# Moving two of the PV accumulation adds from GpSimd instructions to accumulating DMAs

A Trainium2 kernel in raw Bass, reviewed for correctness before it was run.

## The reference

~~~python
import numpy as np
import jax
import jax.numpy as jnp
def _softmax(x, axis=-1):
    return jax.nn.softmax(x, axis=axis)
def _gelu(x):
    return jax.nn.gelu(x, approximate=True)
def _silu(x):
    return jax.nn.silu(x)
def _sigmoid(x):
    return jax.nn.sigmoid(x)
def _layernorm(x, axis=-1, eps=1e-05):
    m = jnp.mean(x, axis=axis, keepdims=True)
    v = jnp.var(x, axis=axis, keepdims=True)
    return (x - m) / jnp.sqrt(v + eps)
def _scatter_add(tgt, idx, src, axis=0):
    return tgt.at[idx].add(src)
def _segment_sum(src, seg, n):
    return jax.ops.segment_sum(src, seg, n)
kernel_name = 'mk_adaln_d1_jaxref_r4_8d4f0b'
def setup_inputs(seed: int=0):
    np.random.seed(seed)
    _w = jnp.asarray
    def _L0_attn_setup():
        import jax, jax.numpy as jnp
        import numpy as np
        import math
        B, L, D, H = (2, 512, 256, 16)
        def _log_sparse_mask(L):
            m = np.zeros((L, L), dtype=bool)
            for i in range(L):
                for k in range(int(math.log2(i + 1)) + 1):
                    j = i - 2 ** k
                    if j >= 0:
                        m[i, j] = True
                m[i, i] = True
            return m
        key = jax.random.key(seed)
        ks = jax.random.split(key, 9)
        s = 0.02
        return {'x': jax.random.normal(ks[0], (B, L, D), dtype=jnp.float32), 'Wq': jax.random.normal(ks[1], (D, D), dtype=jnp.float32) * s, 'bq': jnp.zeros((D,), dtype=jnp.float32), 'Wk': jax.random.normal(ks[2], (D, D), dtype=jnp.float32) * s, 'bk': jnp.zeros((D,), dtype=jnp.float32), 'Wv': jax.random.normal(ks[3], (D, D), dtype=jnp.float32) * s, 'bv': jnp.zeros((D,), dtype=jnp.float32), 'Wo': jax.random.normal(ks[4], (D, D), dtype=jnp.float32) * s, 'bo': jnp.zeros((D,), dtype=jnp.float32)}
    _L0_attn_in = _L0_attn_setup()
    def _L0_ffn_setup():
        import jax, jax.numpy as jnp
        import numpy as np
        BLOCK_SIZE = 32
        FP6_E2M3_MAX = 7.5
        def _build_fp6_e2m3_grid():
            vals = set()
            for bits in range(64):
                s = bits >> 5 & 1
                e = bits >> 3 & 3
                m = bits & 7
                v = m / 8.0 if e == 0 else (1.0 + m / 8.0) * 2.0 ** (e - 1)
                vals.add(-v if s else v)
            return np.array(sorted(vals), dtype=np.float32)
        _GRID = jnp.asarray(_build_fp6_e2m3_grid())
        def _nearest_on_grid(x, grid):
            idx = jnp.clip(jnp.searchsorted(grid, x), 0, grid.shape[0] - 1)
            idx_lo = jnp.maximum(idx - 1, 0)
            v_hi = grid[idx]
            v_lo = grid[idx_lo]
            return jnp.where(jnp.abs(x - v_lo) <= jnp.abs(x - v_hi), v_lo, v_hi)
        def _mx_quantize(t, eps=1e-30):
            rows, K = t.shape
            blocks = t.reshape(rows, K // BLOCK_SIZE, BLOCK_SIZE)
            scales = jnp.maximum(jnp.max(jnp.abs(blocks), axis=-1) / FP6_E2M3_MAX, eps)
            q = _nearest_on_grid(blocks / scales[..., None], _GRID)
            return (q, scales)
        key = jax.random.key(seed)
        k1, k2, k3 = jax.random.split(key, 3)
        x = jax.random.normal(k1, (8, 2048, 256), dtype=jnp.float32)
        weight = jax.random.normal(k2, (256, 256), dtype=jnp.float32) * 0.02
        bias = jax.random.normal(k3, (256,), dtype=jnp.float32) * 0.02
        return {'x': x, 'weight': weight, 'bias': bias}
    _L0_ffn_in = _L0_ffn_setup()
    _L0_c = _w((lambda *s: np.random.randn(*s).astype(np.float32) * 0.05)(8, 256))
    _L0_wmod = _w((lambda *s: np.random.randn(*s).astype(np.float32) * 0.05)(256, 6 * 256) * 256 ** (-0.5))
    _d = {'L0_attn_x': _L0_attn_in['x'], 'L0_attn_Wq': _L0_attn_in['Wq'], 'L0_attn_bq': _L0_attn_in['bq'], 'L0_attn_Wk': _L0_attn_in['Wk'], 'L0_attn_bk': _L0_attn_in['bk'], 'L0_attn_Wv': _L0_attn_in['Wv'], 'L0_attn_bv': _L0_attn_in['bv'], 'L0_attn_Wo': _L0_attn_in['Wo'], 'L0_attn_bo': _L0_attn_in['bo'], 'L0_ffn_weight': _L0_ffn_in['weight'], 'L0_ffn_bias': _L0_ffn_in['bias'], 'L0_c': _L0_c, 'L0_wmod': _L0_wmod}
    _x0 = _d['L0_attn_x']
    _d['L0_attn_x'] = jax.random.normal(jax.random.fold_in(jax.random.key(seed), 1), (8, 512, 256), dtype=_x0.dtype)
    del _x0
    return _d
def reference(L0_attn_x, L0_attn_Wq, L0_attn_bq, L0_attn_Wk, L0_attn_bk, L0_attn_Wv, L0_attn_bv, L0_attn_Wo, L0_attn_bo, L0_ffn_weight, L0_ffn_bias, L0_c, L0_wmod):
    def _L0_attn_ref(x, Wq, bq, Wk, bk, Wv, bv, Wo, bo):
        import jax, jax.numpy as jnp
        import numpy as np
        import math
        B, L, D, H = (2, 512, 256, 16)
        def _log_sparse_mask(L):
            m = np.zeros((L, L), dtype=bool)
            for i in range(L):
                for k in range(int(math.log2(i + 1)) + 1):
                    j = i - 2 ** k
                    if j >= 0:
                        m[i, j] = True
                m[i, i] = True
            return m
        Bx, Lx, Dx = x.shape
        dh = Dx // H
        scale = math.sqrt(dh)
        mask = jnp.asarray(_log_sparse_mask(Lx))
        q = (x @ Wq.T + bq).reshape(Bx, Lx, H, dh)
        k = (x @ Wk.T + bk).reshape(Bx, Lx, H, dh)
        v = (x @ Wv.T + bv).reshape(Bx, Lx, H, dh)
        raw = jnp.einsum('blhd,bmhd->bhlm', q, k)
        scores = jnp.where(mask, raw, 0.0) / scale
        attn = jax.nn.softmax(scores, axis=-1)
        out = jnp.einsum('bhlm,bmhd->blhd', attn, v).reshape(Bx, Lx, Dx)
        return out @ Wo.T + bo
    def _L0_ffn_ref(x, weight, bias):
        import jax, jax.numpy as jnp
        import numpy as np
        BLOCK_SIZE = 32
        FP6_E2M3_MAX = 7.5
        def _build_fp6_e2m3_grid():
            vals = set()
            for bits in range(64):
                s = bits >> 5 & 1
                e = bits >> 3 & 3
                m = bits & 7
                v = m / 8.0 if e == 0 else (1.0 + m / 8.0) * 2.0 ** (e - 1)
                vals.add(-v if s else v)
            return np.array(sorted(vals), dtype=np.float32)
        _GRID = jnp.asarray(_build_fp6_e2m3_grid())
        def _nearest_on_grid(x, grid):
            idx = jnp.clip(jnp.searchsorted(grid, x), 0, grid.shape[0] - 1)
            idx_lo = jnp.maximum(idx - 1, 0)
            v_hi = grid[idx]
            v_lo = grid[idx_lo]
            return jnp.where(jnp.abs(x - v_lo) <= jnp.abs(x - v_hi), v_lo, v_hi)
        def _mx_quantize(t, eps=1e-30):
            rows, K = t.shape
            blocks = t.reshape(rows, K // BLOCK_SIZE, BLOCK_SIZE)
            scales = jnp.maximum(jnp.max(jnp.abs(blocks), axis=-1) / FP6_E2M3_MAX, eps)
            q = _nearest_on_grid(blocks / scales[..., None], _GRID)
            return (q, scales)
        batch_shape = x.shape[:-1]
        in_features = x.shape[-1]
        x2 = x.astype(jnp.float32).reshape(-1, in_features)
        w2 = weight.astype(jnp.float32)
        xq, xs = _mx_quantize(x2)
        wq, ws = _mx_quantize(w2)
        xd = (xq * xs[..., None]).reshape(x2.shape)
        wd = (wq * ws[..., None]).reshape(w2.shape)
        out = xd @ wd.T + bias
        return out.reshape(*batch_shape, -1)
    x = L0_attn_x
    mod = (_silu(L0_c) @ L0_wmod).reshape(L0_c.shape[0], 6, 1, -1)
    sa, ca, ga, sb, cb, gb = (mod[:, 0], mod[:, 1], mod[:, 2], mod[:, 3], mod[:, 4], mod[:, 5])
    ga = (2 * (ga >= 0) - 1) * jnp.maximum(jnp.abs(ga), 0.25)
    gb = (2 * (gb >= 0) - 1) * jnp.maximum(jnp.abs(gb), 0.25)
    h = _layernorm(x, axis=-1) * (1 + ca) + sa
    x = x + ga * _L0_attn_ref(h, L0_attn_Wq, L0_attn_bq, L0_attn_Wk, L0_attn_bk, L0_attn_Wv, L0_attn_bv, L0_attn_Wo, L0_attn_bo)
    h = _layernorm(x, axis=-1) * (1 + cb) + sb
    x = x + gb * _L0_ffn_ref(h, L0_ffn_weight, L0_ffn_bias)
    return x
_drawn_inputs = setup_inputs
def setup_inputs(seed=0):
    import zlib
    import numpy as np
    out = dict(_drawn_inputs(seed))
    spreads = {'L0_attn_bq': (0.0, 0.8),
     'L0_attn_bk': (0.0, 0.8),
     'L0_attn_bv': (0.0, 0.8),
     'L0_attn_bo': (0.0, 0.33)}
    factors = {'L0_attn_Wq': 8.0,
     'L0_attn_Wk': 8.0,
     'L0_attn_Wv': 8.0,
     'L0_attn_Wo': 7.093,
     'L0_ffn_bias': 8.0}
    for name, (base, spread) in spreads.items():
        noise = np.random.default_rng([zlib.crc32(name.encode()), seed]).standard_normal(out[name].shape)
        drawn = base * np.exp(spread * noise) if base else spread * noise
        out[name] = jnp.asarray(drawn.astype(out[name].dtype))
    for name, factor in factors.items():
        out[name] = (out[name] * factor).astype(out[name].dtype)
    return out
~~~

## The kernel before

This version passed the check below.

Parts that the change does not touch are left out, as marked.

~~~python
from contextlib import ExitStack
import concourse.bass as bass
from concourse import mybir
ALU = mybir.AluOpType
ACT = mybir.ActivationFunctionType
F32 = mybir.dt.float32
F32R = mybir.dt.float32r
BF16 = mybir.dt.bfloat16
F8 = mybir.dt.float8e4
AX_X = mybir.AxisListType.X
P = 128
HEADS = 16
LN_EPS = 1e-5
BLOCK = 32
FP6_MAX = 7.5
MX_EPS = 1e-30
TO_E4M3 = 64.0
TIE_DOWN = -(2.0 ** -21) / TO_E4M3
def adaln_block(nc, x, wq, bq, wk, bk, wv, bv, wo, bo, wf, bf, cond, wmod, out):
    B, L, D = x.shape
    NT = L // P
    NC = D // P
    DH = D // HEADS
    HC = HEADS // NC
    INV_SCALE = 1.0 / float(DH) ** 0.5
    NB = D // BLOCK
    MODS = wmod.shape[1] // D
    assert P % DH == 0 and L == 512 and D == 256
    OFFS = [0]
    while 2 * max(OFFS[-1], 1) < L or OFFS[-1] == 0:
        OFFS.append(max(1, 2 * OFFS[-1]))
    NO = len(OFFS)
    assert NO == 10
    SLOT = [2 * (n % 4) + n // 4 for n in range(8)] + [8, 10]
    NS = 11
    REST = NS
    SLOTS = NS + 1
    SCOL = 192
    CHUNKS = SLOTS // 4
    ORDER = [0, 1, 2, REST] + list(range(3, NO))
    NORD = len(ORDER)
    REST_AT = ORDER.index(REST)
    SETS = [[0, 1, 2, 3], [4, 5, 6, 7], [8, 9]]
    A, BB, RING = 0, 1, 2
    NRING = 4
    MERGE = NO
    ADDS = [1, 2, 3, 4, 5, 6, MERGE, 7, 8, 9]
    INTO_A = [2, 4, 6, 7, 8, 9, MERGE]
    NADD = len(ADDS)
    LAST_POOL = [2, 3, 4, 5]
    LAST_DVE = [1, 6, 7, 8, 9]
    GA, GB, CB, SB = range(4)
    NROWS = 4
    NSPLIT = 3
    NX1 = 3
    rows_dram = nc.dram_tensor("mod_rows", [B, NROWS, D], F32, kind="Internal")
    cols_dram = nc.dram_tensor("mod_cols", [B, P, 2 * NC], F32, kind="Internal")
    bias_dram = nc.dram_tensor("gated_biases", [B, NSPLIT, 2, D], BF16, kind="Internal")
    bq_dram = nc.dram_tensor("q_bias_rows", [1, NSPLIT, D], BF16, kind="Internal")
    with ExitStack() as ctx:
        def sb(name, shape, dt=F32):
            return ctx.enter_context(nc.sbuf_tensor(name, shape, dt))
        def sem(name):
            return ctx.enter_context(nc.semaphore(name))
        ps01, ps23, ps45, ps67 = (ctx.enter_context(nc.psum_tensor(f"ps{i}", [P, 2, 512], F32)) for i in range(4))
        ident = sb("ident", [P, P])
        sel_sum = sb("sel_sum", [P, 2, NC, 32])
        sel_bc = sb("sel_bc", [P, 4, NC, P], F32R)
        tie = sb("tie", [P, 1])
        minus_half = sb("minus_half", [P, NT])
        ones3 = sb("ones3", [NSPLIT, L], BF16)
        w_raw = sb("w_raw", [P, 5, NC, D])
        wT = sb("wT", [P, 5, NC, D])
        bias_rows = sb("bias_rows", [2 * NC, P])
        bias_cols = sb("bias_cols", [P, 2 * NC])
        bq_split = sb("bq_split", [1, NSPLIT, D], BF16)
        bias_q = sb("bias_q", [NSPLIT, D], BF16)
        wf_amax = sb("wf_amax", [P, NC * NB])
        wf_scale = sb("wf_scale", [P, NC * NB])
        wf_inv = sb("wf_inv", [P, NC * NB])
        wf_q = sb("wf_q", [P, NC * D], F8)
        siluT = sb("siluT", [P, NC, B])
        pv_buf = sb("pv_buf", [P, RING + NRING, NC, L])
        wmod_sb = pv_buf[:, 0:3, :, :].rearrange("p a c l -> p (a c l)").rearrange("p (k n) -> p k n", k=NC)
        mod = pv_buf[0:B, 3:5, :, :].rearrange("p a c l -> p (a c l)")[:, 0:MODS * D].rearrange("b (m n) -> b m n", n=D)
        split8 = sb("split8", [B, NSPLIT, 2, D], BF16)
        bias_att = sb("bias_att", [NSPLIT, D], BF16)
# ... lines 88 to 107 left out
        mean2, diff2 = (sb(nm, [P, NT]) for nm in ("mean2", "diff2"))
        prod = sb("prod", [P, NO, NC, L])
        s_sb = sb("s_sb", [P, L])
        s2_sb = sb("s2_sb", [64, L])
# ... lines 112 to 164 left out
        s_bffn = sem("ffn_bias_loaded")
        s_xres = sem("x_res_loaded")
        s_out = sem("out_stored")
        s_ln1 = sem("layer_norm1_act_step")
        s_var1 = sem("layer_norm1_variance_ready")
        s_rs1 = sem("layer_norm1_pool_step")
        s_ln2 = sem("layer_norm2_act_step")
        s_ln2d = sem("layer_norm2_dve_step")
        s_var2 = sem("layer_norm2_variance_ready")
        s_rs2 = sem("layer_norm2_pool_step")
        s_xnorm = sem("x_norm_ready")
        s_hTp = sem("hT_in_psum")
        s_hT = sem("hT_ready")
        s_q = sem("q_in_psum")
        s_kp = sem("k_in_psum")
        s_k = sem("k_ready")
        s_vp = sem("v_in_psum")
        s_v = sem("v_ready")
        s_prod = sem("qk_products_ready")
        s_sp = sem("scores_in_psum")
        s_s = sem("scores_ready")
        s_T = sem("scores_by_token")
        s_sm = sem("softmax_dve_step")
        s_max = sem("max_ready")
        s_em = sem("exp_of_max_ready")
        s_d = sem("scores_less_max")
        s_e = sem("exps_ready")
        s_w = sem("weights_normalised")
        s_hi = sem("weights_high_part")
        s_lo = sem("weights_split")
        s_wrp = sem("weight_rows_in_psum")
        s_wr = sem("weight_rows_ready")
        s_bc = sem("weights_broadcast")
        s_acc0 = sem("acc_started")
        s_pv = sem("pv_product_done")
        s_add = sem("pv_pool_added")
        s_addl = sem("pv_last_dve_added")
        s_wog = sem("wo_gated")
        s_wfg = sem("wf_gated")
        s_yp = sem("y_in_psum")
        s_x1 = sem("x1_ready")
        s_post = sem("post_dve_step")
        s_x1n = sem("x1_norm_ready")
        s_mod = sem("x1_norm_scaled")
        s_h2 = sem("h2_ready")
        s_z = sem("zq_ready")
        s_q8 = sem("q8_ready")
        s_xd = sem("xd_ready")
        s_xdTp = sem("xdT_in_psum")
        s_xdT = sem("xdT_ready")
        s_ffp = sem("ffn_in_psum")
        s_outb = sem("out_ready")
        CONST_SUM = 6 + 4 * NC
        CONST_BC = CONST_SUM + 3
        CONST_ALL = CONST_BC + NO - 1
        SETUP_COLS, SETUP_MOD, SETUP_ROWS, SETUP_WF = 6, 7, 14, 20
        NBQ, NGATED = 5, 5
        NLN1, NRS1, NLN2, NLN2D, NRS2 = 3, 2, 3, 3, 2
        NPOST = 3
        NSM = 5
        TILE = [(t // 2, (t % 2) * D) for t in range(NT)]
        LAST = B - 1
        STEPS = range(-3, B + 3)
        def has(i):
            return 0 <= i < B
        def upto(i):
            return min(max(i, 0), B)
        def by_token(ps):
            return ps[:, :, :].rearrange("p k (t c) -> p (k t) c", c=D)
        def over(small, n):
            return small.unsqueeze(2).broadcast_to([small.shape[0], small.shape[1], n])
        def ring(n):
            return pv_buf[:, RING + (n - 1) % NRING]
        def adds_before(b, n):
            return NADD * b + ADDS.index(n) + 1
        def last_adds(n):
            return NADD * LAST + LAST_POOL.index(n) + 1
        def modulate(engine, ops, b):
            engine.wait_ge(s_rowm, 16 * b + 16)
            engine.wait_ge(s_x1n, b + 1)
            ops.tensor_tensor(x1_norm[:, :, :], x1_norm[:, :, :], rows_mod[:, 0:1, :].broadcast_to([P, NT, D]),
                              ALU.mult).then_inc(s_mod, 1)
            engine.wait_ge(s_mod, b + 1)
            if b > 0:
                engine.wait_ge(s_z, b)
            ops.tensor_tensor(h2[:, :, :], x1_norm[:, :, :], rows_mod[:, 1:2, :].broadcast_to([P, NT, D]),
                              ALU.add).then_inc(s_h2, 1)
        block = ctx.enter_context(nc.Block())
        @block.sync
        def _(sp):
            def tokens(ap):
                return ap.rearrange("(t p) c -> p t c", p=P)
            sp.dma_start(cond_sb[:, :], cond).then_inc(s_cond, 16)
            sp.dma_start(bq_row[:, :], bq.rearrange("(o c) -> o c", o=1)).then_inc(s_bqrow, 16)
            for i, bias in enumerate((bk, bv)):
                sp.dma_start(bias_rows[NC * i:NC * i + NC, :], bias.rearrange("(c p) -> c p", p=P)).then_inc(s_small, 16)
            wmod_v = wmod.rearrange("(k p) n -> p k n", p=P)
            n_cols = 2 * D
            sp.dma_start(wmod_sb[:, :, 0:n_cols], wmod_v[:, :, 0:n_cols]).then_inc(s_wmod[0], 16)
            sp.dma_start(x_in[:, :, :], tokens(x[0])).then_inc(s_xin, 16)
            def weight(i):
                v = (wq, wk, wv, wo, wf)[i]
                sp.dma_start(w_raw[:, i, :, :], v.rearrange("(c p) k -> p c k", p=P)).then_inc(s_w_in[i], 16)
            for i in (1, 0, 2):
                weight(i)
            sp.dma_start(wmod_sb[:, :, n_cols:], wmod_v[:, :, n_cols:]).then_inc(s_wmod[1], 16)
            sp.wait_ge(s_bqs, NBQ)
            sp.dma_start(bq_dram.ap(), bq_split[:, :, :]).then_inc(s_bqout, 16)
            weight(3)
            weight(4)
            sp.dma_start(brow[:, 0, :], bo.partition_broadcast(B)).then_inc(s_brow, 16)
            sp.dma_start(brow[:, 1, :], bf.partition_broadcast(B)).then_inc(s_brow, 16)
# ... lines 277 to 350 left out
            sp.wait_ge(s_out, 16 * B)
        @block.gpsimd
        def _(pool):
            nc.gpsimd.memset(ident[:, :], 0.0).then_inc(s_const, 1)
            pool.wait_ge(s_const, 1)
            nc.gpsimd.affine_select(out=ident[:, :], in_=ident[:, :], compare_op=ALU.not_equal, fill=1.0, base=0,
                                    pattern=[[-1, P]], channel_multiplier=1).then_inc(s_const, 1)
            nc.gpsimd.memset(tie[:, :], TIE_DOWN).then_inc(s_const, 1)
            nc.gpsimd.memset(minus_half[:, :], -0.5).then_inc(s_const, 1)
            nc.gpsimd.memset(sel_sum[:, :, :, :], 1.0).then_inc(s_const, 1)
            nc.gpsimd.memset(ones3[:, :], 1.0).then_inc(s_const, 1)
            pool.wait_ge(s_const, 6)
            n = 6
            for half_ in range(2):
                for c in range(NC):
                    base = 16 * half_ + HC * c
                    v = sel_sum[:, half_, c, :]
                    nc.gpsimd.affine_select(out=v, in_=v, compare_op=ALU.is_ge, fill=0.0, base=DH * base,
                                            pattern=[[-DH, 32]], channel_multiplier=1).then_inc(s_const, 1)
                    n += 1
                    pool.wait_ge(s_const, n)
                    nc.gpsimd.affine_select(out=v, in_=v, compare_op=ALU.is_ge, fill=0.0, base=DH - 1 - DH * base,
                                            pattern=[[DH, 32]], channel_multiplier=-1).then_inc(s_const, 1)
                    n += 1
            assert n == CONST_SUM
            nc.gpsimd.memset(sel_bc_f[:, :, :, :], 0.0).then_inc(s_const, 1)
            for part in range(2):
                pool.wait_ge(s_const, CONST_SUM + 1 + part)
                v = sel_bc_f[:, :, :, :].rearrange("p s c (g k) -> p s (c g) k", k=DH)
                nc.gpsimd.affine_select(out=v, in_=v, compare_op=ALU.not_equal, fill=1.0, base=-16 * part,
                                        pattern=[[-32, 4], [-1, HEADS], [0, DH]],
                                        channel_multiplier=1).then_inc(s_const, 1)
            for n in range(1, NO):
                nc.gpsimd.memset(prod[:, n, :, 0:OFFS[n]], 0.0).then_inc(s_const, 1)
            def split_gated_biases():
                pool.wait_ge(s_cset, SETUP_ROWS)
                nc.gpsimd.tensor_copy(split8[:, 0], gated8[:, :, :]).then_inc(s_split, 1)
                pool.wait_ge(s_split, 1)
                nc.gpsimd.tensor_tensor(rest8[:, :, :], gated8[:, :, :], split8[:, 0], ALU.subtract).then_inc(s_split, 1)
                pool.wait_ge(s_split, 2)
                nc.gpsimd.tensor_copy(split8[:, 1], rest8[:, :, :]).then_inc(s_split, 1)
                pool.wait_ge(s_split, 3)
                nc.gpsimd.tensor_tensor(rest8[:, :, :], rest8[:, :, :], split8[:, 1], ALU.subtract).then_inc(s_split, 1)
                pool.wait_ge(s_split, 4)
                nc.gpsimd.tensor_copy(split8[:, 2], rest8[:, :, :]).then_inc(s_split, 1)
            def gate_projection(b):
                pool.wait_ge(s_rowga, 16 * b + 16)
                if b == 0:
                    pool.wait_ge(s_wTe, 4)
                else:
                    pool.wait_ge(s_yp, b)
                nc.gpsimd.tensor_tensor(wo_g[:, :, :], wT[:, 3, :, :],
                                        row_ga[:, :, :].broadcast_to([P, NC, D]), ALU.mult).then_inc(s_wog, 1)
            def gate_ffn(b):
                pool.wait_ge(s_rowgb, 16 * b + 16)
                if b == 0:
                    pool.wait_ge(s_wTe, 5)
                else:
                    pool.wait_ge(s_ffp, 2 * b)
                nc.gpsimd.tensor_tensor(wf_g[:, :, :], wT[:, 4, :, :],
                                        row_gb[:, :, :].broadcast_to([P, NC, D]), ALU.mult).then_inc(s_wfg, 1)
            def rstd_before(b):
                pool.wait_ge(s_var1, b + 1)
                if b > 0:
                    pool.wait_ge(s_xnorm, b)
                nc.gpsimd.tensor_tensor(rstd1[:, :], var1[:, :], minus_half[:, :], ALU.pow).then_inc(s_rs1, 1)
                pool.wait_ge(s_rs1, NRS1 * b + 1)
                nc.gpsimd.tensor_tensor(shift1[:, :], negmean1[:, :], rstd1[:, :], ALU.mult).then_inc(s_rs1, 1)
            def rstd_after(b):
                pool.wait_ge(s_var2, b + 1)
                nc.gpsimd.tensor_tensor(rstd2[:, :], var2[:, :], minus_half[:, :], ALU.pow).then_inc(s_rs2, 1)
                pool.wait_ge(s_rs2, NRS2 * b + 1)
                nc.gpsimd.tensor_tensor(shift2[:, :], negmean2[:, :], rstd2[:, :], ALU.mult).then_inc(s_rs2, 1)
            def add(b, n):
                i = ADDS.index(n)
                to_a = n in INTO_A
                o = 0 if n == MERGE else OFFS[n]
                if n != MERGE:
                    pool.wait_ge(s_pv, NO * b + n + 1)
                if to_a:
                    pool.wait_ge(s_acc0, b + 1)
                if i:
                    pool.wait_ge(s_add, NADD * b + i)
                dst = pv_buf[:, A if to_a else BB, :, o:L]
                src = pv_buf[:, BB] if n == MERGE else ring(n)
                nc.gpsimd.tensor_tensor(dst, dst, src[:, :, o:L], ALU.add).then_inc(s_add, 1)
            def add_last(n):
                pool.wait_ge(s_pv, NO * LAST + n + 1)
                if n == LAST_POOL[0]:
                    pool.wait_ge(s_acc0, LAST + 1)
                else:
                    pool.wait_ge(s_add, last_adds(n) - 1)
                o = OFFS[n]
                dst = pv_buf[:, A, :, o:L]
                nc.gpsimd.tensor_tensor(dst, dst, ring(n)[:, :, o:L], ALU.add).then_inc(s_add, 1)
            for b in STEPS:
                if b == 0:
                    split_gated_biases()
                if has(b - 2) and b - 2 != LAST:
                    modulate(pool, nc.gpsimd, b - 2)
                if has(b - 3):
                    gate_ffn(b - 3)
                if has(b):
                    gate_projection(b)
                if has(b + 3):
                    rstd_before(b + 3)
                if has(b) and b != LAST:
                    for n in ADDS[0:3]:
                        add(b, n)
                    if has(b - 1):
                        rstd_after(b - 1)
                    for n in ADDS[3:]:
                        add(b, n)
                if b == LAST:
                    rstd_after(b - 1)
                    for n in LAST_POOL:
                        add_last(n)
                if b - 1 == LAST:
                    rstd_after(LAST)
        @block.tensor
        def _(pe):
            pe.wait_ge(s_const, 3)
            pe.wait_ge(s_cset, 3)
            for k in range(NC):
                mm = nc.tensor.transpose(ps23[:, 0, B * k:B * k + B], silu[:, P * k:P * k + P], ident[0:B, 0:B])
            mm.then_inc(s_pset, 1)
            def modulation(dst, j):
                for k in range(NC):
                    mm = nc.tensor.matmul(dst, siluT[:, k, :], wmod_sb[:, k, 512 * j:512 * j + 512],
                                          start=(k == 0), stop=(k == NC - 1))
                return mm
            pe.wait_ge(s_aset, 2)
            pe.wait_ge(s_wmod[0], 16)
            modulation(ps45[0:B, 0, :], 0).then_inc(s_pset, 1)
            pe.wait_ge(s_cset, 5)
            for j in range(2 * NC):
                mm = nc.tensor.transpose(ps23[:, 1, B * j:B * j + B], mod[:, j // NC, P * (j % NC):P * (j % NC) + P],
                                         ident[0:B, 0:B])
            pe.wait_ge(s_small, 32)
            mm = nc.tensor.transpose(ps23[:, 1, 64:64 + 2 * NC], bias_rows[:, :], ident[0:2 * NC, 0:2 * NC])
            mm.then_inc(s_pset, 1)
            def weight_transposes(i):
                if i < 4:
                    pe.wait_ge(s_w_in[i], 16)
                if i == 3:
                    pe.wait_ge(s_wTe, 3)
                if i == 4:
                    pe.wait_ge(s_cset, SETUP_WF)
                    pe.wait_ge(s_pv, NO)
                ps = (ps01, ps67, ps45, ps45, ps45)[i]
                for k in range(NC):
# ... lines 502 to 512 left out
            def h_transposes(b):
                pe.wait_ge(s_xnorm, b + 1)
                if b == 0:
                    pe.wait_ge(s_cset, SETUP_COLS)
                else:
                    pe.wait_ge(s_v, 2 * b)
                for t in range(NT):
# ... lines 520 to 532 left out
            def q_rows(b):
                if b == 0:
                    pe.wait_ge(s_bq, 16)
                    pe.wait_ge(s_const, 6)
                else:
                    pe.wait_ge(s_prod, NO * b)
                for j in range(NC):
                    nc.tensor.matmul(ps01[:, j, :], bias_q[:, P * j:P * j + P], ones3[:, :], start=True, stop=False)
# ... lines 541 to 544 left out
            def v_rows(b, j):
                if b == 0:
                    pe.wait_ge(s_k, NC)
                else:
                    pe.wait_ge(s_wr, CHUNKS * (b - 1) + (3, 2)[j])
                for k in range(NC):
# ... lines 551 to 553 left out
            def head_sums(b, which):
                pe.wait_ge(s_prod, NO * b + max(SETS[which]) + 1)
                if which == 0:
                    pe.wait_ge(s_k, NC * upto(b + 2))
# ... lines 558 to 570 left out
            def scores_by_token(b):
                pe.wait_ge(s_s, 2 * b + 2)
                if b == 0:
                    pe.wait_ge(s_cset, SETUP_MOD)
                else:
                    pe.wait_ge(s_pv, NO * (b - 1) + NO - 1)
                for t in range(NT):
                    col = SCOL * (t % 2)
# ... lines 579 to 596 left out
            def broadcast(b, k):
                s = REST if ORDER[k] == REST else SLOT[ORDER[k]]
                ps = (ps45, ps67)[k % 2]
                if k == 0:
                    if b == 0:
                        pe.wait_ge(s_selbc, 1)
                        pe.wait_ge(s_wTe, 4)
                    else:
                        pe.wait_ge(s_pv, NO * b)
                    if b == 1:
                        pe.wait_ge(s_wTe, 5)
# ... lines 608 to 611 left out
                if k >= 2:
                    if ORDER[k - 2] == REST:
                        pe.wait_ge(s_acc0, b + 1)
                    else:
                        pe.wait_ge(s_pv, NO * b + ORDER[k - 2] + 1)
                pe.wait_ge(s_wr, CHUNKS * b + s // 4 + 1)
                for c in range(NC):
# ... lines 619 to 621 left out
            def project(b):
                pe.wait_ge(s_batt, 16 * b + 16)
                if has(b + 1):
                    pe.wait_ge(s_d, b + 2)
                else:
                    pe.wait_ge(s_pv, NO * b + NO - 1)
                for k2 in range(2):
                    nc.tensor.matmul(ps67[:, k2, :].rearrange("p (t c) -> p t c", c=D), ones3[:, 0:P],
                                     bias_att[:, :].unsqueeze(1).broadcast_to([NSPLIT, 2, D]), start=True, stop=False)
                pe.wait_ge(s_wog, b + 1)
                def add_up(part, last):
                    for t in range(NT):
                        k2, col = TILE[t]
                        for k in range(NC):
                            mm = nc.tensor.matmul(ps67[:, k2, col:col + D], pv_buf[:, part, k, P * t:P * t + P],
                                                  wo_g[:, k, :], start=False,
                                                  stop=last and t % 2 == 1 and k == NC - 1)
                    return mm
                if b == LAST:
                    pe.wait_ge(s_add, last_adds(LAST_POOL[-1]))
                    add_up(A, False)
                    pe.wait_ge(s_addl, len(LAST_DVE))
                    mm = add_up(BB, True)
                else:
                    pe.wait_ge(s_add, NADD * (b + 1))
                    mm = add_up(A, True)
                mm.then_inc(s_yp, 1)
            def xd_transposes(b):
                pe.wait_ge(s_xd, b + 1)
                pe.wait_ge(s_pv, NO * upto(b + 3))
                for t in range(NT):
                    for c in range(NC):
                        mm = nc.tensor.transpose(ps45[:, c, P * t:P * t + P], xd[:, t, P * c:P * c + P], ident[:, :])
                mm.then_inc(s_xdTp, 1)
            def ffn(b, half_):
                if half_ == 0:
# ... lines 658 to 661 left out
                    if b > 0:
                        pe.wait_ge(s_outb, 2 * b)
                else:
                    pe.wait_ge(s_outb, 2 * b + 1)
                nc.tensor.matmul(ps23[:, 0, :].rearrange("p (t c) -> p t c", c=D), ones3[:, 0:P],
# ... lines 667 to 735 left out
        def _(act):
# ... lines 737 to 795 left out
            def h_modulated(b):
                act.wait_ge(s_hTp, b + 1)
                if b == 0:
                    act.wait_ge(s_cset, SETUP_COLS)
                    mod_cols = cols8[:, 0, :]
                else:
                    act.wait_ge(s_cols, 16 * b)
                    mod_cols = cols
# ... lines 804 to 807 left out
            def evacuate_k(b, j):
                act.wait_ge(s_kp, NC * b + j + 1)
                if b > 1:
                    act.wait_ge(s_prod, NO * (b - 1))
                nc.scalar.activation(kT[:, b % 2, j, :], ps23[:, j, :], ACT.Identity,
                                     bias=bias_cols[:, j:j + 1]).then_inc(s_k, 1)
            def evacuate_v(b):
                if b > 1:
                    act.wait_ge(s_pv, NO * (b - 1))
                    act.wait_ge(s_acc0, b - 1)
                for i, c in enumerate((1, 0)):
                    act.wait_ge(s_vp, NC * b + i + 1)
# ... lines 820 to 829 left out
            def start_acc(b):
# ... lines 831 to 834 left out
                for c in range(NC):
                    ins = nc.scalar.activation(pv_buf[:, A, c, :], ps67[:, c, :], ACT.Copy,
                                               scale=v_sum[:, b % 2, c:c + 1])
                ins.then_inc(s_acc0, 1)
            for b in STEPS:
                main, pre, ahead, norm1 = has(b), has(b + 1), has(b + 2), has(b + 3)
# ... lines 841 to 906 left out
        def _(dve):
            def chain(s, per, b):
                k = [0]
                def link(ins):
                    k[0] += 1
                    ins.then_inc(s, 1)
                    dve.wait_ge(s, per * b + k[0])
                return link, k
            link, k = chain(s_bqs, 0, 0)
            dve.wait_ge(s_bqrow, 16)
# ... lines 917 to 923 left out
            dve.wait_ge(s_aset, 1)
            link(nc.vector.tensor_scalar(cond_e[:, :], cond_e[:, :], 1.0, None, ALU.add))
            link(nc.vector.reciprocal(cond_r[:, :], cond_e[:, :]))
            link(nc.vector.tensor_tensor(silu[:, :], cond_sb[:, :], cond_r[:, :], ALU.mult))
            dve.wait_ge(s_pset, 2)
            mod_flat = mod[:, :, :].rearrange("b m n -> b (m n)")
            link(nc.vector.tensor_copy(mod_flat[:, 0:2 * D], ps45[0:B, 0, :]))
            link(nc.vector.tensor_scalar(mod[:, 1, :], mod[:, 1, :], 1.0, None, ALU.add))
            dve.wait_ge(s_pset, 3)
            nc.vector.tensor_copy(bias_cols[:, :], ps23[:, 1, 64:64 + 2 * NC])
            link(nc.vector.tensor_copy(cols8[:, :, :], ps23[:, 1, 0:2 * NC * B].rearrange("p (j b) -> p b j", b=B)))
            assert k[0] == SETUP_COLS
            def setup_rows():
# ... lines 937 to 941 left out
                for i, m in enumerate((2, 5)):
                    nc.vector.tensor_scalar(sgn[:, i, :], mod[:, m, :], 0.0, 2.0, ALU.is_ge, ALU.mult)
                    link(nc.vector.tensor_scalar(mag[:, i, :], mod[:, m, :], -1.0, None, ALU.mult))
                    link(nc.vector.scalar_tensor_tensor(out=mag[:, i, :], in0=mod[:, m, :], scalar=0.25,
                                                        in1=mag[:, i, :], op0=ALU.max, op1=ALU.max))
                nc.vector.tensor_scalar(rows8[:, CB, :], mod[:, 4, :], 1.0, None, ALU.add)
                link(nc.vector.tensor_copy(rows8[:, SB, :], mod[:, 3, :]))
                link(nc.vector.scalar_tensor_tensor(out=rows8[:, GA:GB + 1, :], in0=sgn[:, :, :], scalar=-1.0,
                                                    in1=mag[:, :, :], op0=ALU.add, op1=ALU.mult))
                dve.wait_ge(s_brow, 32)
                link(nc.vector.tensor_tensor(gated8[:, :, :], rows8[:, GA:GB + 1, :], brow[:, :, :], ALU.mult))
                assert k[0] == SETUP_ROWS
            def setup_ffn_weight():
# ... lines 955 to 965 left out
                link(nc.vector.tensor_scalar(wf_q[:, :], w_raw[:, 4, :, :].rearrange("p c k -> p (c k)"), TIE_DOWN,
                                             None, ALU.add, saturate=False))
                link(nc.vector.tensor_tensor(wf_b, wf_qb, over(wf_scale[:, :], BLOCK), ALU.mult))
                assert k[0] == SETUP_WF
            def last_variance():
# ... lines 971 to 975 left out
                dve.wait_ge(s_rs2, NRS2 * LAST)
                nc.vector.tensor_tensor(mean2[:, :], stats2[:, :, 1], stats2[:, :, 4], ALU.add)
                nc.vector.tensor_tensor(diff2[:, :], stats2[:, :, 1], stats2[:, :, 4], ALU.subtract)
                link(nc.vector.tensor_tensor(var2[:, :], stats2[:, :, 2], stats2[:, :, 5], ALU.add))
                nc.vector.tensor_scalar(negmean2[:, :], mean2[:, :], -0.5, None, ALU.mult)
                nc.vector.tensor_scalar(var2[:, :], var2[:, :], 1.0 / D, LN_EPS, ALU.mult, ALU.add)
                link(nc.vector.scalar_tensor_tensor(out=diff2[:, :], in0=diff2[:, :], scalar=0.25, in1=diff2[:, :],
                                                    op0=ALU.mult, op1=ALU.mult))
                nc.vector.tensor_tensor(var2[:, :], var2[:, :], diff2[:, :], ALU.add).then_inc(s_var2, 1)
                assert k[0] == NLN2D
            def qk_product(b, n):
                if n == 0:
                    dve.wait_ge(s_q, b + 1)
                    dve.wait_ge(s_k, NC * (b + 1))
                    if b > 0:
                        dve.wait_ge(s_sp, 2 * b)
                o = OFFS[n]
                nc.vector.tensor_tensor(prod[:, n, :, o:L], ps01[:, :, o:L], kT[:, b % 2, :, 0:L - o],
                                        ALU.mult).then_inc(s_prod, 1)
            def residual(b):
                dve.wait_ge(s_yp, b + 1)
                dve.wait_ge(s_xres, 16 * b + 16)
                nc.vector.tensor_tensor(x1[:, b % NX1], by_token(ps67), x_res[:, :, :], ALU.add).then_inc(s_x1, 1)
            def block_maxima(b):
                link, k = chain(s_post, NPOST, b)
# ... lines 1001 to 1019 left out
            def result(b, half_):
# ... lines 1021 to 1024 left out
                nc.vector.tensor_tensor(outb[:, t, :], ps23[:, 0, :].rearrange("p (t c) -> p t c", c=D),
                                        x1[:, b % NX1, t, :], ALU.add).then_inc(s_outb, 1)
            def scores_view(k2, order):
                v = ps67[:, k2, 0:2 * SCOL].rearrange("p (t s h) -> p t s h", t=2, h=HEADS)[:, :, 0:NS, :]
                return v.rearrange(f"p t s h -> {order}")
            def softmax_max(b):
                link, k = chain(s_sm, NSM, b)
# ... lines 1032 to 1043 left out
            def per_head(v, n):
                return v[:, :, :].unsqueeze(2).broadcast_to([P, NT, n, HEADS])
            def softmax_weights(b):
                link, k = chain(s_sm, NSM, b)
                k[0] = 1
                dve.wait_ge(s_em, b + 1)
                dve.wait_ge(s_e, b + 1)
                link(nc.vector.tensor_tensor(w[:, :, 0:NS, :], e[:, :, :, :], per_head(em, NS), ALU.subtract))
                link(nc.vector.tensor_reduce(z_sum[:, :, :], w[:, :, 0:NS, :].rearrange("p t s h -> p t h s"), AX_X,
                                             ALU.add))
                link(nc.vector.scalar_tensor_tensor(out=z_all[:, :, :], in0=em[:, :, :], scalar=float(L),
                                                    in1=z_sum[:, :, :], op0=ALU.mult, op1=ALU.add))
                link(nc.vector.reciprocal(z_inv[:, :, :], z_all[:, :, :]))
                nc.vector.tensor_tensor(w[:, :, REST, :], em[:, :, :], z_inv[:, :, :], ALU.mult)
                nc.vector.tensor_tensor(w[:, :, 0:NS, :], w[:, :, 0:NS, :], per_head(z_inv, NS),
                                        ALU.mult).then_inc(s_w, 1)
                assert k[0] == NSM
            def softmax_low(b):
                dve.wait_ge(s_hi, b + 1)
                nc.vector.tensor_tensor(w_split[:, :, :, 1, :], w[:, :, :, :],
                                        w_split[:, :, :, 0, :].bitcast(F32), ALU.subtract).then_inc(s_lo, 1)
            def pv_product(b, n):
                o = OFFS[n]
                k = ORDER.index(n)
                ps = (ps45, ps67)[k % 2]
                dve.wait_ge(s_bc, NORD * b + k + 1)
                if n == 0:
                    dve.wait_ge(s_v, 2 * b + 2)
                    if b > 0:
                        dve.wait_ge(s_add, adds_before(b - 1, MERGE))
                    dst = pv_buf[:, BB]
                else:
                    if n == 1 and b > 0:
                        dve.wait_ge(s_add, NADD * b)
                    if n > NRING:
                        if b == LAST:
                            if n - NRING in LAST_DVE:
                                dve.wait_ge(s_addl, LAST_DVE.index(n - NRING) + 1)
                            else:
                                dve.wait_ge(s_add, last_adds(n - NRING))
                        else:
                            dve.wait_ge(s_add, adds_before(b, n - NRING))
                    dst = ring(n)
                nc.vector.tensor_tensor(dst[:, :, o:L], ps[:, :, o:L], vT[:, b % 2, :, 0:L - o],
                                        ALU.mult).then_inc(s_pv, 1)
            def add_last(n):
                o = OFFS[n]
                i = LAST_DVE.index(n)
                dve.wait_ge(s_pv, NO * LAST + n + 1)
                if i:
                    dve.wait_ge(s_addl, i)
                dst = pv_buf[:, BB, :, o:L]
                nc.vector.tensor_tensor(dst, dst, ring(n)[:, :, o:L], ALU.add).then_inc(s_addl, 1)
            for b in STEPS:
                main, pre = has(b), has(b + 1)
                def qk(*ns):
                    if pre:
                        for n in ns:
                            qk_product(b + 1, n)
                def pv(n):
                    if main:
                        pv_product(b, n)
                        if b == LAST and n - 1 in LAST_DVE:
                            add_last(n - 1)
                if main:
                    softmax_max(b)
                if has(b - 3):
                    dequantise(b - 3)
                if b == 1:
                    setup_ffn_weight()
                if main:
                    softmax_weights(b)
                qk(0)
                if main:
                    softmax_low(b)
                qk(1)
                if has(b - 1):
# ... lines 1121 to 1157 left out
_INS = ["L0_attn_x", "L0_attn_Wq", "L0_attn_bq", "L0_attn_Wk", "L0_attn_bk", "L0_attn_Wv", "L0_attn_bv", "L0_attn_Wo",
        "L0_attn_bo", "L0_ffn_weight", "L0_ffn_bias", "L0_c", "L0_wmod"]
def kernel(**inputs):
# ... lines 1161 to 1165 left out
    for name in _INS:
        a = np.ascontiguousarray(inputs[name])
        arrays[f"in_{name}"] = a
        args.append(nc.dram_tensor(f"in_{name}", a.shape, mybir.dt.from_np(a.dtype), kind="ExternalInput").ap())
    out = nc.dram_tensor("out_x", arrays["in_L0_attn_x"].shape, F32, kind="ExternalOutput").ap()
    adaln_block(nc, *args, out)
    r = run_bass_kernel_spmd(nc, [arrays], core_ids=[0])
    return r.results[0]["out_x"]
~~~

## The change

For every batch but the last, the ten PV terms are summed into the accumulators `A` and `BB`, and until now GpSimd did every one of these additions. The change hands terms 2 and 4 to accumulating DMAs issued from the GpSimd queue, term 2 into `A` and term 4 into `BB`, so that the Pool cores have two large elementwise adds fewer per batch. Term 5 moves to `A`, the Pool list shrinks to eight adds, and a new semaphore `s_addd` tells Pool and VectorE when a DMA add has landed. The last batch keeps its split between Pool and VectorE.

~~~diff
--- before.py
+++ after.py
@@ -43,10 +43,11 @@
     SETS = [[0, 1, 2, 3], [4, 5, 6, 7], [8, 9]]
     A, BB, RING = 0, 1, 2
     NRING = 4
     MERGE = NO
-    ADDS = [1, 2, 3, 4, 5, 6, MERGE, 7, 8, 9]
-    INTO_A = [2, 4, 6, 7, 8, 9, MERGE]
+    ADDS = [1, 3, 5, 6, MERGE, 7, 8, 9]
+    DMA_ADDS = [2, 4]
+    INTO_A = [2, 5, 6, 7, 8, 9, MERGE]
     NADD = len(ADDS)
     LAST_POOL = [2, 3, 4, 5]
     LAST_DVE = [1, 6, 7, 8, 9]
     GA, GB, CB, SB = range(4)
@@ -197,8 +198,9 @@
         s_bc = sem("weights_broadcast")
         s_acc0 = sem("acc_started")
         s_pv = sem("pv_product_done")
         s_add = sem("pv_pool_added")
+        s_addd = sem("pv_dma_added")
         s_addl = sem("pv_last_dve_added")
         s_wog = sem("wo_gated")
         s_wfg = sem("wf_gated")
         s_yp = sem("y_in_psum")
@@ -236,8 +238,10 @@
         def ring(n):
             return pv_buf[:, RING + (n - 1) % NRING]
         def adds_before(b, n):
             return NADD * b + ADDS.index(n) + 1
+        def dma_adds(b, n):
+            return 16 * (len(DMA_ADDS) * b + DMA_ADDS.index(n) + 1)
         def last_adds(n):
             return NADD * LAST + LAST_POOL.index(n) + 1
         def modulate(engine, ops, b):
             engine.wait_ge(s_rowm, 16 * b + 16)
@@ -426,15 +430,26 @@
                 to_a = n in INTO_A
                 o = 0 if n == MERGE else OFFS[n]
                 if n != MERGE:
                     pool.wait_ge(s_pv, NO * b + n + 1)
-                if to_a:
-                    pool.wait_ge(s_acc0, b + 1)
+                if n == 5:
+                    pool.wait_ge(s_addd, dma_adds(b, 2))
+                if n == MERGE:
+                    pool.wait_ge(s_addd, dma_adds(b, 4))
                 if i:
                     pool.wait_ge(s_add, NADD * b + i)
                 dst = pv_buf[:, A if to_a else BB, :, o:L]
                 src = pv_buf[:, BB] if n == MERGE else ring(n)
                 nc.gpsimd.tensor_tensor(dst, dst, src[:, :, o:L], ALU.add).then_inc(s_add, 1)
+            def dma_add(b, n):
+                pool.wait_ge(s_pv, NO * b + n + 1)
+                if n == 2:
+                    pool.wait_ge(s_acc0, b + 1)
+                else:
+                    pool.wait_ge(s_add, adds_before(b, 3))
+                o = OFFS[n]
+                nc.gpsimd.dma_start(pv_buf[:, A if n in INTO_A else BB, :, o:L], ring(n)[:, :, o:L],
+                                    accum_op=ALU.add).then_inc(s_addd, 16)
             def add_last(n):
                 pool.wait_ge(s_pv, NO * LAST + n + 1)
                 if n == LAST_POOL[0]:
                     pool.wait_ge(s_acc0, LAST + 1)
@@ -454,13 +469,15 @@
                     gate_projection(b)
                 if has(b + 3):
                     rstd_before(b + 3)
                 if has(b) and b != LAST:
-                    for n in ADDS[0:3]:
-                        add(b, n)
+                    add(b, 1)
+                    dma_add(b, 2)
+                    add(b, 3)
+                    dma_add(b, 4)
                     if has(b - 1):
                         rstd_after(b - 1)
-                    for n in ADDS[3:]:
+                    for n in ADDS[2:]:
                         add(b, n)
                 if b == LAST:
                     rstd_after(b - 1)
                     for n in LAST_POOL:
@@ -1080,8 +1097,10 @@
                             if n - NRING in LAST_DVE:
                                 dve.wait_ge(s_addl, LAST_DVE.index(n - NRING) + 1)
                             else:
                                 dve.wait_ge(s_add, last_adds(n - NRING))
+                        elif n - NRING in DMA_ADDS:
+                            dve.wait_ge(s_addd, dma_adds(b, n - NRING))
                         else:
                             dve.wait_ge(s_add, adds_before(b, n - NRING))
                     dst = ring(n)
                 nc.vector.tensor_tensor(dst[:, :, o:L], ps[:, :, o:L], vT[:, b % 2, :, 0:L - o],
~~~

## The check

The check is the build for the chip, then a run in the instruction-level simulator with its race detector on. The run must end, and the outputs must be finite and agree with the reference within bounds. The ways it can end:

A. it passes
B. a data race: two accesses to the same memory (SBUF, PSUM or DRAM) that nothing orders, a PSUM bank conflict among them
C. a semaphore race: a wait that different increments can meet, or an increment or clear that is not ordered with a wait and can change what the wait sees
D. deadlock or hang: instructions wait on each other for ever, whether the build finds the cycle, the simulator stops, or the run times out
E. NaN or inf turns up in an output or on the way
F. wrong values: finite, but they differ from the reference by more than the check allows
G. a read of memory that was never written or still holds another tile's data, or an access out of bounds
H. the build refuses the kernel: no space, an operand or instruction that the hardware rules do not allow, or a check of the builder such as low-precision accumulation
I. the chip stops the program with an error

## The review, before the run

The riskiest part is the new semaphore, because both DMAs of a batch increment it and one of its thresholds lies between them.

**`s_addd` counts.** `dma_adds(b, 2)` is 16(2b+1) and `dma_adds(b, 4)` is 16(2b+2). For b = 0 these are 16 and 32. Pool issues `add(b, 1)`, `dma_add(b, 2)`, `add(b, 3)`, `dma_add(b, 4)`.

The second DMA is gated by `s_pv >= NO*b + 5` and by `pool.wait_ge(s_add, adds_before(b, 3))`. Neither needs the first DMA to have finished. Product 4 writes a different ring slot, and add 3 touches only `BB` and ring slot 2. The first product that waits for DMA 2 is product 6, which comes later. Both DMAs may therefore be in flight together on one semaphore.

Two waits use the middle threshold. One is `if n == 5: pool.wait_ge(s_addd, dma_adds(b, 2))`. The other is product 6 on VectorE, `dve.wait_ge(s_addd, dma_adds(b, n - NRING))`. For b = 0 each waits for 16 while up to 32 increments can arrive in any mix. Nine engines of DMA 2 plus seven of DMA 4 reach 16.

The Trainium skill, "DMA: Bandwidth & Descriptors", says that two in-flight DMAs sharing a semaphore can meet the earlier wait too soon, and that one queue does not order completions. Add 5 would then read and write `A` under DMA 2's read-modify-write. Product 6 would overwrite ring slot 1 while DMA 2 still reads it.

Elsewhere the kernel avoids this shape. `s_w_in[i]` and `s_wmod[0]`/`s_wmod[1]` are separate where waits are separate, and `s_small` and `s_brow` are waited for only at their full 32.

**Upper threshold.** MERGE and product 8 wait for 16(2b+2), which needs every increment of both DMAs. The next batch's DMA 2 is issued after MERGE on Pool and needs a later product, so it cannot help meet that wait. Safe.

**`s_add` counts.** `ADDS` has eight entries. Pool calls adds 1 and 3, then `ADDS[2:]`, which is six, so the total matches `NADD = 8`. `adds_before` gives 8b+1, 8b+2 and 8b+3 for terms 1, 3 and 5, matching program order. `last_adds` starts from 8·LAST. Safe.

**Buffer `A`.** `start_acc` writes it and Pool waits for `s_acc0` before issuing DMA 2. Dropping that wait from `add` is covered by the DMA chain, provided the middle wait really means DMA 2.

**Buffer `BB`.** Product 0, then adds 1 and 3, then DMA 4 after add 3, then MERGE after the full count. Safe. The next batch's product 0 waits for MERGE.

**Ring slots.** Terms 2 and 6 share slot 1, and terms 4 and 8 share slot 3. Slots 0 and 2 stay on `s_add`. Product 1 of the next batch waits for all eight adds. Apart from slot 1's middle threshold these are safe.

**Last batch.** The `b == LAST` branch comes before the new `elif`, so it never waits on `s_addd`.

**Deadlock.** `dma_add(b, 4)` now precedes `rstd_after(b - 1)`, so Pool waits for product 4 before that step. The broadcast for product 4 needs `s_acc0`, `s_pv` and weight rows already needed for `REST`. No visible cycle, though the omitted engine orders are not fully checkable.

**Legality, shapes and numerics.** Accumulation is on the GpSimd queue, which is required. Both sides are fp32, with rows of 510 and 504 elements at equal extents, and neither is PSUM. Moving term 5 to `A` and term 4 to `BB` changes only the summation order. Every element read was written earlier.

The place that deserves least trust is the 16(2b+1) wait on `s_addd`. A checker that treats same-queue DMA completions as ordered would let it through; otherwise it should be reported as an ambiguous wait before any data access.

A 22%, B 7%, C 61%, D 3%, E 0.5%, F 2.5%, G 0.5%, H 3%, I 0.5%.

Forecast: C.

## The result

The version failed with a semaphore race.

~~~text
SemaphoreRace: DVE (I-2847) waits for semaphore $164 pv_dma_added >= 16, which can be met by Pool (I-291) (incremented it to 16) and also by Pool (I-297) (incremented it to 32): on hardware the wait may pass after either.
~~~

## The repair

A later version passed the same check. Against the failing version:

~~~diff
--- before.py
+++ after.py
@@ -193,19 +193,19 @@
         s_w = sem("weights_normalised")
         s_hi = sem("weights_high_part")
         s_lo = sem("weights_split")
         s_wrp = sem("weight_rows_in_psum")
         s_wr = sem("weight_rows_ready")
         s_bc = sem("weights_broadcast")
         s_acc0 = sem("acc_started")
         s_pv = sem("pv_product_done")
         s_add = sem("pv_pool_added")
-        s_addd = sem("pv_dma_added")
+        s_addd = {n: sem(f"pv_dma_added_{n}") for n in DMA_ADDS}
         s_addl = sem("pv_last_dve_added")
         s_wog = sem("wo_gated")
         s_wfg = sem("wf_gated")
         s_yp = sem("y_in_psum")
         s_x1 = sem("x1_ready")
         s_post = sem("post_dve_step")
         s_x1n = sem("x1_norm_ready")
         s_mod = sem("x1_norm_scaled")
         s_h2 = sem("h2_ready")
@@ -233,20 +233,18 @@
             return min(max(i, 0), B)
         def by_token(ps):
             return ps[:, :, :].rearrange("p k (t c) -> p (k t) c", c=D)
         def over(small, n):
             return small.unsqueeze(2).broadcast_to([small.shape[0], small.shape[1], n])
         def ring(n):
             return pv_buf[:, RING + (n - 1) % NRING]
         def adds_before(b, n):
             return NADD * b + ADDS.index(n) + 1
-        def dma_adds(b, n):
-            return 16 * (len(DMA_ADDS) * b + DMA_ADDS.index(n) + 1)
         def last_adds(n):
             return NADD * LAST + LAST_POOL.index(n) + 1
         def modulate(engine, ops, b):
             engine.wait_ge(s_rowm, 16 * b + 16)
             engine.wait_ge(s_x1n, b + 1)
             ops.tensor_tensor(x1_norm[:, :, :], x1_norm[:, :, :], rows_mod[:, 0:1, :].broadcast_to([P, NT, D]),
                               ALU.mult).then_inc(s_mod, 1)
             engine.wait_ge(s_mod, b + 1)
             if b > 0:
@@ -426,35 +424,35 @@
                 pool.wait_ge(s_rs2, NRS2 * b + 1)
                 nc.gpsimd.tensor_tensor(shift2[:, :], negmean2[:, :], rstd2[:, :], ALU.mult).then_inc(s_rs2, 1)
             def add(b, n):
                 i = ADDS.index(n)
                 to_a = n in INTO_A
                 o = 0 if n == MERGE else OFFS[n]
                 if n != MERGE:
                     pool.wait_ge(s_pv, NO * b + n + 1)
                 if n == 5:
-                    pool.wait_ge(s_addd, dma_adds(b, 2))
+                    pool.wait_ge(s_addd[2], 16 * b + 16)
                 if n == MERGE:
-                    pool.wait_ge(s_addd, dma_adds(b, 4))
+                    pool.wait_ge(s_addd[4], 16 * b + 16)
                 if i:
                     pool.wait_ge(s_add, NADD * b + i)
                 dst = pv_buf[:, A if to_a else BB, :, o:L]
                 src = pv_buf[:, BB] if n == MERGE else ring(n)
                 nc.gpsimd.tensor_tensor(dst, dst, src[:, :, o:L], ALU.add).then_inc(s_add, 1)
             def dma_add(b, n):
                 pool.wait_ge(s_pv, NO * b + n + 1)
                 if n == 2:
                     pool.wait_ge(s_acc0, b + 1)
                 else:
                     pool.wait_ge(s_add, adds_before(b, 3))
                 o = OFFS[n]
                 nc.gpsimd.dma_start(pv_buf[:, A if n in INTO_A else BB, :, o:L], ring(n)[:, :, o:L],
-                                    accum_op=ALU.add).then_inc(s_addd, 16)
+                                    accum_op=ALU.add).then_inc(s_addd[n], 16)
             def add_last(n):
                 pool.wait_ge(s_pv, NO * LAST + n + 1)
                 if n == LAST_POOL[0]:
                     pool.wait_ge(s_acc0, LAST + 1)
                 else:
                     pool.wait_ge(s_add, last_adds(n) - 1)
                 o = OFFS[n]
                 dst = pv_buf[:, A, :, o:L]
                 nc.gpsimd.tensor_tensor(dst, dst, ring(n)[:, :, o:L], ALU.add).then_inc(s_add, 1)
@@ -1093,19 +1091,19 @@
                     if n == 1 and b > 0:
                         dve.wait_ge(s_add, NADD * b)
                     if n > NRING:
                         if b == LAST:
                             if n - NRING in LAST_DVE:
                                 dve.wait_ge(s_addl, LAST_DVE.index(n - NRING) + 1)
                             else:
                                 dve.wait_ge(s_add, last_adds(n - NRING))
                         elif n - NRING in DMA_ADDS:
-                            dve.wait_ge(s_addd, dma_adds(b, n - NRING))
+                            dve.wait_ge(s_addd[n - NRING], 16 * b + 16)
                         else:
                             dve.wait_ge(s_add, adds_before(b, n - NRING))
                     dst = ring(n)
                 nc.vector.tensor_tensor(dst[:, :, o:L], ps[:, :, o:L], vT[:, b % 2, :, 0:L - o],
                                         ALU.mult).then_inc(s_pv, 1)
             def add_last(n):
                 o = OFFS[n]
                 i = LAST_DVE.index(n)
                 dve.wait_ge(s_pv, NO * LAST + n + 1)
~~~

## Which parts matter

Each of these was run through the same check:

- the repair without its part at lines 242 to 243 (from `def dma_adds(b, n):`) of the failing version: passed the check

## Why

The fault is one semaphore shared by two DMAs that can be in flight together, with a wait at the value between them. `dma_add` ends in `accum_op=ALU.add).then_inc(s_addd, 16)` for both term 2 and term 4. The thresholds come from `return 16 * (len(DMA_ADDS) * b + DMA_ADDS.index(n) + 1)`, so term 2 maps to 16(2b+1) and term 4 to 16(2b+2).

A threshold of 16 arises only for b = 0 and term 2. On VectorE that is `dve.wait_ge(s_addd, dma_adds(b, n - NRING))` with n = 6, so I-2847 belongs to product 6 of batch 0. Only `dma_add` increments `s_addd`, and Pool issues term 2 before term 4. The increments to 16 (I-291) and to 32 (I-297) are therefore the DMAs of terms 2 and 4 of batch 0.

Nothing places DMA 4 after the completion of DMA 2, or after VectorE's wait. Pool's order is `add(b, 1)`, `dma_add(b, 2)`, `add(b, 3)`, `dma_add(b, 4)`. The second DMA waits for `s_pv` at product 4 and for `s_add` at add 3, and neither depends on DMA 2 having landed. Product 4 uses ring slot 3, and add 3 touches `BB` and ring slot 2. VectorE reaches the wait before product 6 only after product 4, so DMA 4 can already be running. Either increment can then meet the wait for 16, which is what the message says.

Pool's own `pool.wait_ge(s_addd, dma_adds(b, 2))` before add 5 stands on the same threshold, after both DMAs in Pool's order. The message names only the VectorE wait. Whether the Pool wait would also have been reported is not settled.

The repair replaces the semaphore with `s_addd = {n: sem(f"pv_dma_added_{n}") for n in DMA_ADDS}`. The increment becomes `.then_inc(s_addd[n], 16)`, and the waits become `s_addd[2]`, `s_addd[4]` and `s_addd[n - NRING]` at `16 * b + 16`. These lines belong together, since a wait and its increment must name the same semaphore and count.

This is a cure, not a silencing of the check. The next increment of `s_addd[2]` is the next batch's DMA 2. Pool issues it after its own add 5 and MERGE of this batch, and only after product 2 of the next batch, which VectorE runs after it has passed the wait before product 6. The next DMA 4 likewise follows MERGE on Pool and product 8 on VectorE. Each wait can thus pass only once its own DMA has made all sixteen increments.

The MERGE and product 8 waits at 16(2b+2) were already unambiguous, because they needed every increment of both DMAs and the next batch's DMA 2 is issued only after both waits have passed. They changed only because the counter was split.

Deleting `def dma_adds(b, n):` has nothing to do with the fault. The repair with that function kept passed, and after the other edits nothing calls it. The remaining parts of the repair were not run one by one.

The run stopped on the race, so whether this version would have given wrong values is not shown.

## On a chip

Harm is possible on a chip. The Trainium skill, "DMA: Bandwidth & Descriptors", says that all 16 engines of such a DMA add one each, that two DMAs in flight on one semaphore can pass the earlier wait too soon, and that this left stale data on trn2 in one test program. In this kernel product 6 could overwrite ring slot 1 while DMA 2 still reads it, and add 5 could update `A` in the middle of the accumulate; this rests on that page and the code, and no chip run is shown.

## The review in hindsight

The review named both the cause and the letter. The deciding step was to ask what keeps the second DMA behind the first: "Neither needs the first DMA to have finished." It checked this against the ring slot of product 4 and the buffers of add 3, and then found the two waits that use the middle threshold. One of them, the wait before product 6, is the one in the message. It also separated the safe upper threshold from the unsafe middle one, which the repair's reasoning bears out.

Its arithmetic of nine increments from one DMA and seven from the other describes hardware. The tool's message names whole increments to 16 and to 32, and the ambiguity is the same either way.

One soft place is the reserve that a checker may treat same-queue DMA completions as ordered; the 22% on A seems to rest on it. The page that the review itself cited says that one queue does not order completions, and the message agrees.

## What to carry to other kernels

When work moves from an engine instruction to a DMA, go through every wait on its completion semaphore and ask whether a second DMA on that semaphore can be issued before the wait has passed. An engine's running count with thresholds in the middle does not by itself carry over to DMAs, because issuing them from one queue does not order their completions. Where DMAs can be in flight beside one another, check that each wait either names a semaphore of its own DMA's or asks for the total of all of them; for the next trip's DMA it is enough that it is issued only after every wait of this trip has passed. Whether the bytes that the DMAs read and write are kept apart from other accesses is a separate check.
